# Order of the GpSimd set-up memsets and residual adds, with their waits, in a fused attention and expert layer

A Trainium2 kernel in raw Bass, reviewed for correctness before it was run.

## The reference

~~~python
import numpy as np
import jax
import jax.numpy as jnp
def _softmax(x, axis=-1):
    return jax.nn.softmax(x, axis=axis)
def _gelu(x):
    return jax.nn.gelu(x, approximate=True)
def _silu(x):
    return jax.nn.silu(x)
def _sigmoid(x):
    return jax.nn.sigmoid(x)
def _layernorm(x, axis=-1, eps=1e-05):
    m = jnp.mean(x, axis=axis, keepdims=True)
    v = jnp.var(x, axis=axis, keepdims=True)
    return (x - m) / jnp.sqrt(v + eps)
def _scatter_add(tgt, idx, src, axis=0):
    return tgt.at[idx].add(src)
def _segment_sum(src, seg, n):
    return jax.ops.segment_sum(src, seg, n)
kernel_name = 'mk_prb_d1_jaxref_r8_7d2753'
def setup_inputs(seed: int=0):
    np.random.seed(seed)
    _w = jnp.asarray
    def _L0_attn_setup():
        import jax, jax.numpy as jnp
        import numpy as np
        N_HEADS = 16
        key = jax.random.key(seed)
        ks = jax.random.split(key, 9)
        B, S, D = (2, 256, 256)
        s = 0.02
        return {'X': jax.random.normal(ks[0], (B, S, D), jnp.float32), 'Wq': jax.random.normal(ks[1], (D, D), jnp.float32) * s, 'bq': jax.random.normal(ks[2], (D,), jnp.float32) * s, 'Wk': jax.random.normal(ks[3], (D, D), jnp.float32) * s, 'bk': jax.random.normal(ks[4], (D,), jnp.float32) * s, 'Wv': jax.random.normal(ks[5], (D, D), jnp.float32) * s, 'bv': jax.random.normal(ks[6], (D,), jnp.float32) * s, 'Wo': jax.random.normal(ks[7], (D, D), jnp.float32) * s, 'bo': jax.random.normal(ks[8], (D,), jnp.float32) * s}
    _L0_attn_in = _L0_attn_setup()
    def _L0_ffn_setup():
        import jax, jax.numpy as jnp
        import numpy as np
        RANK = 64
        SCALING = 1.0 / RANK
        TEMPERATURE = 1.0
        key = jax.random.key(seed)
        k_x, k_a, k_b, k_w = jax.random.split(key, 4)
        B_, S, D = (4, 256, 256)
        E, R, O = (8, RANK, 256)
        x = jax.random.normal(k_x, (B_, S, D), dtype=jnp.float32)
        A = jax.random.normal(k_a, (E, R, D), dtype=jnp.float32) * (1.0 / np.sqrt(D))
        Bw = jax.random.normal(k_b, (E, O, R), dtype=jnp.float32) * 0.02
        Wr = jax.random.normal(k_w, (E, D), dtype=jnp.float32) * (1.0 / np.sqrt(D))
        br = jnp.zeros((E,), dtype=jnp.float32)
        return {'x': x, 'A': A, 'B': Bw, 'Wr': Wr, 'br': br}
    _L0_ffn_in = _L0_ffn_setup()
    _d = {'L0_attn_X': _L0_attn_in['X'], 'L0_attn_Wq': _L0_attn_in['Wq'], 'L0_attn_bq': _L0_attn_in['bq'], 'L0_attn_Wk': _L0_attn_in['Wk'], 'L0_attn_bk': _L0_attn_in['bk'], 'L0_attn_Wv': _L0_attn_in['Wv'], 'L0_attn_bv': _L0_attn_in['bv'], 'L0_attn_Wo': _L0_attn_in['Wo'], 'L0_attn_bo': _L0_attn_in['bo'], 'L0_ffn_A': _L0_ffn_in['A'], 'L0_ffn_B': _L0_ffn_in['B'], 'L0_ffn_Wr': _L0_ffn_in['Wr'], 'L0_ffn_br': _L0_ffn_in['br']}
    _x0 = _d['L0_attn_X']
    _d['L0_attn_X'] = jax.random.normal(jax.random.fold_in(jax.random.key(seed), 1), (1, 1024, 256), dtype=_x0.dtype)
    del _x0
    return _d
def reference(L0_attn_X, L0_attn_Wq, L0_attn_bq, L0_attn_Wk, L0_attn_bk, L0_attn_Wv, L0_attn_bv, L0_attn_Wo, L0_attn_bo, L0_ffn_A, L0_ffn_B, L0_ffn_Wr, L0_ffn_br):
    def _L0_attn_ref(X, Wq, bq, Wk, bk, Wv, bv, Wo, bo):
        import jax, jax.numpy as jnp
        import numpy as np
        N_HEADS = 16
        B, S, D = X.shape
        H = N_HEADS
        d_head = D // H
        scale = jnp.asarray(1.0 / np.sqrt(np.sqrt(d_head)), X.dtype)
        Q = (X @ Wq.T + bq).reshape(B, S, H, d_head) * scale
        K = (X @ Wk.T + bk).reshape(B, S, H, d_head) * scale
        V = (X @ Wv.T + bv).reshape(B, S, H, d_head)
        scores = jnp.einsum('bqhd,bkhd->bhqk', Q, K)
        causal = jnp.tril(jnp.ones((S, S), bool))
        scores = jnp.where(causal[None, None], scores, -jnp.inf)
        attn = jax.nn.softmax(scores.astype(jnp.float32), axis=-1).astype(X.dtype)
        out = jnp.einsum('bhqk,bkhd->bqhd', attn, V).reshape(B, S, D)
        return out @ Wo.T + bo
    def _L0_ffn_ref(x, A, B, Wr, br):
        import jax, jax.numpy as jnp
        import numpy as np
        RANK = 64
        SCALING = 1.0 / RANK
        TEMPERATURE = 1.0
        batch, seq, d = x.shape
        E, out_dim = (B.shape[0], B.shape[1])
        x_flat = x.reshape(-1, d)
        logits = (x_flat @ Wr.T + br) / TEMPERATURE
        probs = jax.nn.softmax(logits, axis=-1)
        expert_idx = jnp.argmax(probs, axis=-1)
        expert_weight = jnp.max(probs, axis=-1)
        h = jnp.einsum('nd,erd->ner', x_flat, A)
        y = jnp.einsum('ner,eor->neo', h, B) * SCALING
        sel = jnp.take_along_axis(y, expert_idx[:, None, None], axis=1)[:, 0, :]
        out_flat = sel * expert_weight[:, None]
        return out_flat.reshape(batch, seq, out_dim)
    x = L0_attn_X
    xn = _layernorm(x, axis=-1)
    x = x + _L0_attn_ref(xn, L0_attn_Wq, L0_attn_bq, L0_attn_Wk, L0_attn_bk, L0_attn_Wv, L0_attn_bv, L0_attn_Wo, L0_attn_bo) + _L0_ffn_ref(xn, L0_ffn_A, L0_ffn_B, L0_ffn_Wr, L0_ffn_br)
    return x
_drawn_inputs = setup_inputs
def setup_inputs(seed=0):
    import zlib
    import numpy as np
    out = dict(_drawn_inputs(seed))
    spreads = {'L0_ffn_br': (0.0, 2.0)}
    factors = {'L0_attn_Wq': 8.0,
     'L0_attn_bq': 8.0,
     'L0_attn_Wk': 8.0,
     'L0_attn_bk': 64.0,
     'L0_attn_Wv': 6.465,
     'L0_attn_bv': 8.0,
     'L0_attn_Wo': 5.095,
     'L0_attn_bo': 7.977,
     'L0_ffn_A': 8.0,
     'L0_ffn_B': 8.0,
     'L0_ffn_Wr': 8.0}
    for name, (base, spread) in spreads.items():
        noise = np.random.default_rng([zlib.crc32(name.encode()), seed]).standard_normal(out[name].shape)
        drawn = base * np.exp(spread * noise) if base else spread * noise
        out[name] = jnp.asarray(drawn.astype(out[name].dtype))
    for name, factor in factors.items():
        out[name] = (out[name] * factor).astype(out[name].dtype)
    return out
~~~

## The kernel before

This version failed with a data race:

~~~text
RaceCondition: Serialization hazard (Pool instruction with Q7 core 6 writing SBUF partitions 96-111 then Pool instruction with Q7 core 0 writing SBUF partitions 96-111): the earlier instruction is Pool instruction #18 and engine Pool is only synchronized with Pool instructions through #8 when the current instruction issues; two Q7 cores both reading, or both writing, the same 16 SBUF partitions at the same time can corrupt data and hang the Pool engine (seen on trn2 hardware). Make the Pool engine wait for the earlier instruction's completion before it issues the current one.
Earlier instruction:
I-169 :  PL Memset out=[dt.float32@prio_set+7:[[8, 128], [1, 1]]] mode=Const constant=1065353216  update:S[s_prio]++1
Current instruction:
I-170 :  PL Memset out=[dt.bfloat16@k_stack_set+1572864:[[16384, 2], [1, 16384]]] mode=Const constant=16256  update:S[s_kone]++1
~~~

~~~python
from contextlib import ExitStack
import concourse.bass as bass
from concourse import mybir
F32 = mybir.dt.float32
BF16 = mybir.dt.bfloat16
ALU = mybir.AluOpType
ACT = mybir.ActivationFunctionType
AX = mybir.AxisListType
P = 128
LOW = -3.0e38
EPS = 1e-5
def layer_kernel(nc, X, Wq, bq, Wk, bk, Wv, bv, Wo, bo, A, B, Wr, br, out):
    _, S, D = X.shape
    E, R, _ = A.shape
    H = 16
    DH = D // H
    SCALE = DH ** -0.25
    T = S // P
    C = D // P
    ER = E * R
    ERC = ER // P
    HALF = S // 2
    HB = HALF // P
    G = 4
    PARTS = 6
    KR = PARTS * DH
    MR = KR + 2
    VW = 32
    NP = 3
    LAG = 2
    units = [(0, 0), (0, 1), (1, 1), (2, 1), (3, 1), (1, 0), (2, 0), (3, 0)]
    NU = len(units)
    steps = [(u, kb) for u, (g, j) in enumerate(units) for kb in range(HB * (j + 1))]
    NS = len(steps)
    first_step = [min(s for s in range(NS) if steps[s][0] == u) for u in range(NU)]
    last_step = [max(s for s in range(NS) if steps[s][0] == u) for u in range(NU)]
    diagonal = [kb >= HB * units[u][1] for u, kb in steps]
    hidden_before = [sum(diagonal[:s]) for s in range(NS + 1)]
    mx_tiles = []
    for u, (g, j) in enumerate(units):
        for qb in range(HB * j, HB * j + HB):
            for h in range(G):
                if j:
                    mx_tiles.append((u, qb, h, 0, HALF))
                mx_tiles.append((u, qb, h, HALF * j, P * (qb - HB * j + 1)))
    mx_end = [max(i for i, t in enumerate(mx_tiles) if t[0] == u) + 1 for u in range(NU)]
    DUE = 3
    PRE = 44
    def mx_by(s):
        for u in range(1, NU):
            due = first_step[u] - DUE
            if s < due:
                s0 = first_step[u - 1] - DUE if u > 1 else -1
                n0 = mx_end[u - 1] if u > 1 else PRE
                return n0 + (mx_end[u] - n0) * (s - s0) // (due - s0)
        return mx_end[-1]
    fills = [("wk", 0), ("wq", 0), ("x", 0), ("x", 1), ("kq", 0), ("kq", 1), ("x", 2), ("x", 3),
             ("kq", 2), ("kq", 3), ("wr", 0), ("lg", 0), ("wv", 0)] \
        + [("at", c) for c in range(C)] + [("kq", i) for i in range(4, 8)] \
        + [("v", i) for i in range(T // 2)] + [("bt", i) for i in range(2)] + [("wo", 0)]
    NB = 4
    for t in range(T + 2):
        if t < T:
            fills.append(("h", t))
        if 1 <= t <= T:
            fills.append(("ht", t - 1))
        if t >= 2:
            fills.append(("y", t - 2))
    reader = {"wk": "act", "wq": "act", "x": "act", "kq": "act", "wr": "act", "lg": "dve", "wv": "act",
              "at": "act", "v": "dve", "bt": "act", "wo": "act", "h": "dve", "ht": "act", "y": "dve"}
    def read_by(i):
        who = reader[fills[i][0]]
        return who, sum(reader[f[0]] == who for f in fills[:i + 1])
    at_fill = {f: i for i, f in enumerate(fills)}
    pe_jobs = []
    done = 0
    n_h = at_fill[("h", 0)]
    for i, f in enumerate(fills):
        pe_jobs.append(("fill", (f,)))
        share = PRE * (i + 1 - n_h) // (len(fills) - n_h)
        while i >= n_h and done < share:
            pe_jobs.append(("mx", (done,)))
            done += 1
        if f == ("y", 4):
            assert done >= mx_end[0]
            pe_jobs.append(("m", (0,)))
    END = NS + 8
    turn_at = {last_step[u] + 3: u for u in range(NU)}
    m_at = {first_step[u] - DUE + 1: u for u in range(1, NU)}
    hT_at, out_at = {}, {}
    for n, u in enumerate((4, NU - 1)):
        tail = 0 if u == NU - 1 else 1
        for i in range(2):
            hT_at.setdefault(last_step[u] + 3 + tail * (1 + i), []).append(2 * n + i)
            out_at.setdefault(last_step[u] + 3 + tail * (3 + i), []).append(2 * n + i)
    for s in range(END):
        if s < NS:
            pe_jobs.append(("st", (s,)))
        while done < mx_by(s):
            pe_jobs.append(("mx", (done,)))
            done += 1
        if s in m_at:
            pe_jobs.append(("m", (m_at[s],)))
        if LAG <= s < NS + LAG:
            pe_jobs.append(("pv", (s - LAG,)))
        if s in turn_at:
            pe_jobs.append(("turn", (turn_at[s],)))
        for n in hT_at.get(s, []):
            pe_jobs.append(("hT", (n,)))
        for n in out_at.get(s, []):
            pe_jobs.append(("out", (n,)))
    assert done == len(mx_tiles)
    misc_uses = [(w, k[0]) for w, k in pe_jobs if w in ("m", "turn", "hT") or (w == "out" and k[0] < 2)]
    dve_jobs = []
    for w, k in pe_jobs:
        if w == "fill":
            what, i = k[0]
            if what == "kq":
                dve_jobs.append(("cut", (i,)))
            elif what == "lg":
                dve_jobs.append(("lg", ()))
            elif what in ("v", "h", "y"):
                dve_jobs.append((what, (i,)))
            if k[0] == ("kq", 5):
                dve_jobs.append(("choice", ()))
        elif w in ("mx", "out"):
            dve_jobs.append((w, k))
        elif w == "turn":
            dve_jobs.append(("norm", k))
    act_jobs = {}
    for at, u in m_at.items():
        act_jobs.setdefault(at + 1, []).append(("m", u))
    for u in range(NU):
        act_jobs.setdefault(last_step[u] + 3, []).append(("acc", u))
    for at, ns in hT_at.items():
        act_jobs.setdefault(at + 1, []).extend(("hT", n) for n in ns)
    kq_items = [(w, c, j) for c in range(C) for j in range(2) for w in ("k", "q")]
    with ExitStack() as ctx:
        def sb(name, shape, dt=F32):
            return ctx.enter_context(nc.sbuf_tensor(name, shape, dt))
        def sem(name):
            return ctx.enter_context(nc.semaphore(name))
        x_sb = sb("x_sb", [P, T, D])
        xn_sb = sb("xn_sb", [P, T, D])
        xnT = sb("xnT", [P, C, S])
        w_raw = {n: sb(f"{n}_raw", [P, C, D]) for n in ("wk", "wq", "wv", "wo")}
        w_T = {n: sb(f"{n}_T", [P, C, D]) for n in ("wk", "wq", "wv", "wo")}
        a_raw = sb("a_raw", [P, ERC, D])
        a_T = sb("a_T", [P, C, ER])
        b_raw = sb("b_raw", [P, C, E, R])
        b_T = sb("b_T", [P, ERC, D])
        wr_raw = sb("wr_raw", [E, D])
        wr_T = sb("wr_T", [P, C, E])
        bias_k = sb("bias_k", [P, C])
        bias_q = sb("bias_q", [P, C])
        half_bias = {"k": sb("half_bk", [P, C]), "q": sb("half_bq", [P, C])}
        bv_all = sb("bv_all", [P, D])
        bo_all = sb("bo_all", [P, D])
        br_all = sb("br_all", [P, E])
        ident = sb("ident", [P, P])
        ident_bf = sb("ident_bf", [P, P], BF16)
        causal = sb("causal", [P, HALF])
        prio = sb("prio", [P, E])
        stats = sb("stats", [P, T, 6])
        mv = sb("mv", [P, T, 2])
        veps = sb("veps", [P, T])
        std = sb("std", [P, T])
        rstd = sb("rstd", [P, T])
        nmr = sb("nmr", [P, T])
        full = sb("full", [P, 2, HALF])
        rest = sb("rest", [P, 2, HALF])
        NPT = 4
        parts = sb("parts", [P, NPT, 3, HALF], BF16)
        stack = {"k": sb("k_stack", [P, H, S], BF16), "q": sb("q_stack", [P, H, S], BF16)}
        v_aug = sb("v_aug", [P, T, H, VW])
        prob = sb("prob", [P, NP, G, HALF])
        heads = xn_sb
        hm = sb("hm", [P, 2, ER])
        hmT = sb("hmT", [P, 2, ERC, P])
        acc_sb = hm
        headsT = hmT[:].rearrange("p b q n -> p b (q n)")
        masked = sb("masked", [P, HALF])
        pm = sb("pm", [P, 2, 2, G, HB])
        mpart = sb("mpart", [P, 2, HB, 2, G], BF16)
        mrow = sb("mrow", [2 * G, 2, HALF], BF16)
        rsum = sb("rsum", [P, HB, G])
        lg = sb("lg", [P, T, E])
        ex = sb("ex", [P, T, E])
        cand = sb("cand", [P, T, E])
        onehot = sb("onehot", [P, T, E])
        r1 = sb("r1", [P, T])
        r2 = sb("r2", [P, T])
        r3 = sb("r3", [P, T])
        wgt = sb("wgt", [P, T])
        bank = [ctx.enter_context(nc.psum_tensor(f"bank{i}", [P, 512], F32)) for i in range(4)]
        mx_bank = bank[0:2]
        acc_bank = bank[2]
        misc = bank[3]
        def out_bank(n):
            return misc if n < 2 else mx_bank[n - 2]
        st = [ctx.enter_context(nc.psum_tensor(f"st{i}", [P, 2, 512], F32)) for i in range(2)]
        fill_bank = [st[0][:, 0, :], st[0][:, 1, :], st[1][:, 0, :], st[1][:, 1, :]]
        scratch = nc.dram_tensor("stack_scratch", (2 * C * 2, H // C, DH, PARTS, HALF), BF16, kind="Internal").ap()
        l_x = [sem(f"l_x{j}") for j in range(2)]
        l_w = {n: sem(f"l_{n}") for n in ("wk", "wq", "wv", "wo", "a", "b", "wr")}
        l_bkq = sem("l_bkq")
        l_bv = sem("l_bv")
        l_bo = sem("l_bo")
        l_br = sem("l_br")
        s_ident0 = sem("s_ident0")
        s_ident = sem("s_ident")
        s_const0 = sem("s_const0")
        s_causal = sem("s_causal")
        s_prio = sem("s_prio")
        s_vone = sem("s_vone")
        s_kone = sem("s_kone")
        s_veps = sem("s_veps")
        s_std = sem("s_std")
        s_nmr = sem("s_nmr")
        s_xn = sem("s_xn")
        s_bias = sem("s_bias")
        s_xb = sem("s_xb")
        filled = sem("filled")
        read_act = sem("read_act")
        read_dve = sem("read_dve")
        freed = {"act": read_act, "dve": read_dve}
        s_part1 = sem("s_part1")
        s_parts = sem("s_parts")
        s_scr = [sem(f"s_scr{i}") for i in range(8)]
        s_stack = [sem(f"s_stack{i}") for i in range(8)]
        s_lm = sem("s_lm")
        s_ex = sem("s_ex")
        dve_chain = sem("dve_chain")
        mx_ready = sem("mx_ready")
        mx_taken = sem("mx_taken")
        m_split = sem("m_split")
        m_turned = sem("m_turned")
        m_row = sem("m_row")
        m_there = [sem(f"m_there{u}") for u in range(NU)]
        st_ready = sem("st_ready")
        exp_done = sem("exp_done")
        hidden = sem("hidden")
        pv_done = sem("pv_done")
        acc_taken = sem("acc_taken")
        acc_turned = sem("acc_turned")
        heads_there = sem("heads_there")
        hT_ready = sem("hT_ready")
        hT_taken = sem("hT_taken")
        o_ready = sem("o_ready")
        o_there = sem("o_there")
        s_out = sem("s_out")
        block = ctx.enter_context(nc.Block())
        xin = X.rearrange("b (t p) c -> p (b t) c", p=P)
        xout = out.rearrange("b (t p) c -> p (b t) c", p=P)
        @block.sync
        def _(sp):
            sp.dma_start(x_sb[:, 0:HB, :], xin[:, 0:HB, :]).then_inc(l_x[0], 16)
            for n, w in (("wk", Wk), ("wq", Wq)):
                sp.dma_start(w_raw[n][:], w.rearrange("(a p) c -> p a c", p=P)).then_inc(l_w[n], 16)
            sp.dma_start(bias_k[:], bk.rearrange("(a p) -> p a", p=P), allow_slow_non_contiguous=True).then_inc(l_bkq, 16)
            sp.dma_start(bias_q[:], bq.rearrange("(a p) -> p a", p=P), allow_slow_non_contiguous=True).then_inc(l_bkq, 16)
            sp.dma_start(x_sb[:, HB:T, :], xin[:, HB:T, :]).then_inc(l_x[1], 16)
            sp.dma_start(wr_raw[:], Wr).then_inc(l_w["wr"], 16)
            sp.dma_start(br_all[:], br.partition_broadcast(P)).then_inc(l_br, 16)
            sp.dma_start(w_raw["wv"][:], Wv.rearrange("(a p) c -> p a c", p=P)).then_inc(l_w["wv"], 16)
            sp.dma_start(a_raw[:], A.rearrange("e r c -> (e r) c").rearrange("(a p) c -> p a c", p=P))\
              .then_inc(l_w["a"], 16)
            sp.dma_start(bv_all[:], bv.partition_broadcast(P)).then_inc(l_bv, 16)
            sp.dma_start(bo_all[:], bo.partition_broadcast(P)).then_inc(l_bo, 16)
            for a in range(C):
                sp.dma_start(b_raw[:, a], B[:, a * P:(a + 1) * P, :].rearrange("e p r -> p e r"))\
                  .then_inc(l_w["b"], 16)
            sp.dma_start(w_raw["wo"][:], Wo.rearrange("(a p) c -> p a c", p=P)).then_inc(l_w["wo"], 16)
            for i, (w, c, j) in enumerate(kq_items):
                sp.wait_ge(s_parts, i + 1)
                to = scratch[i].rearrange("h d s n -> (h d) s n")
                src = parts[:, i % NPT]
                runs = ((0, 0, 3), (3, 0, 2), (5, 0, 1)) if w == "q" else None
                if w == "q":
                    for s0, p0, n in runs:
                        sp.dma_start(to[:, s0:s0 + n, :], src[:, p0:p0 + n, :]).then_inc(s_scr[i], 16)
                else:
                    for s0, p0, n in ((0, 0, 3), (3, 1, 2), (5, 2, 1)):
                        sp.dma_start(to[:, s0:s0 + n, :],
                                     src[:, p0:p0 + 1, :].broadcast_to([P, n, HALF]))\
                          .then_inc(s_scr[i], 16)
                sp.wait_ge(s_scr[i], 48)
                sp.dma_start(stack[w][0:KR, c * 8:c * 8 + 8, j * HALF:(j + 1) * HALF],
                             scratch[i].rearrange("h d s n -> (d s) h n")).then_inc(s_stack[i], 16)
            for u, (g, j) in enumerate(units):
                sp.wait_ge(m_row, u + 1)
                for k in range(2):
                    sp.dma_start(stack["q"][KR + k:KR + k + 1, g * G:g * G + G, j * HALF:(j + 1) * HALF],
                                 mrow[k * G:(k + 1) * G, u % 2, :]).then_inc(m_there[u], 16)
            for n in range(4):
                sp.wait_ge(o_there, n + 1)
                t = (1 - n // 2) * HB + 2 * (n % 2)
                sp.dma_start(xout[:, t:t + 2, :], x_sb[:, t:t + 2, :]).then_inc(s_out, 16)
            sp.wait_ge(s_out, 16 * T // 2)
        @block.gpsimd
        def _(pool):
            nc.gpsimd.memset(ident[:], 0.0).then_inc(s_ident0, 1)
            pool.wait_ge(s_ident0, 1)
            nc.gpsimd.affine_select(out=ident[:], in_=ident[:], compare_op=ALU.not_equal, fill=1.0, base=0,
                                    pattern=[[-1, P]], channel_multiplier=1).then_inc(s_ident, 1)
            nc.gpsimd.memset(causal[:], 0.0).then_inc(s_const0, 1)
            pool.wait_ge(s_ident, 1)
            nc.gpsimd.tensor_copy(ident_bf[:], ident[:]).then_inc(s_ident, 1)
            pool.wait_ge(s_const0, 1)
            nc.gpsimd.affine_select(out=causal[:], in_=causal[:], compare_op=ALU.is_ge, fill=LOW,
                                    base=HALF - P, pattern=[[-1, HALF]], channel_multiplier=1)\
              .then_inc(s_causal, 1)
            for e in range(E):
                last = nc.gpsimd.memset(prio[:, e:e + 1], float(E - e))
            last.then_inc(s_prio, 1)
            nc.gpsimd.memset(stack["k"][KR:MR, :, :], 1.0).then_inc(s_kone, 1)
            nc.gpsimd.memset(v_aug[:, :, :, DH:VW], 0.0).then_inc(s_vone, 1)
            pool.wait_ge(s_vone, 1)
            nc.gpsimd.memset(v_aug[:, :, :, DH:DH + 1], 1.0).then_inc(s_vone, 1)
            pool.wait_ge(l_bo, 16)
            pool.wait_ge(s_xn, T)
            for t in range(T):
                last = nc.gpsimd.tensor_tensor(x_sb[:, t, :], x_sb[:, t, :], bo_all[:], ALU.add)
                last.then_inc(s_xb, 1)
            for s, (u, kb) in enumerate(steps):
                if diagonal[s]:
                    pool.wait_ge(exp_done, 2 * s + 2)
                    seen = prob[:, s % NP, :, 0:P]
                    nc.gpsimd.affine_select(out=seen, in_=seen, compare_op=ALU.is_ge, fill=0.0, base=0,
                                            pattern=[[0, G], [1, P]], channel_multiplier=-1)\
                      .then_inc(hidden, 1)
        @block.scalar
        def _(act):
            def take(f):
                act.wait_ge(filled, at_fill[f] + 1)
                return fill_bank[at_fill[f] % NB]
            def copy_fill(f, dst):
                nc.scalar.copy(dst, take(f)[:, 0:dst.free_size()]).then_inc(read_act, 1)
            def std_of(j):
                act.wait_ge(s_veps, j + 1)
                nc.scalar.activation(std[:, j * HB:(j + 1) * HB], veps[:, j * HB:(j + 1) * HB], ACT.Sqrt)\
                  .then_inc(s_std, 1)
            def keys_queries(i):
                w, c, j = kq_items[i]
                src = take(("kq", i))
                if i >= 2:
                    act.wait_ge(s_parts, i - 1)
                if i >= NPT:
                    act.wait_ge(s_scr[i - NPT], 48)
                nc.scalar.activation(full[:, i % 2, :], src, ACT.Identity, bias=half_bias[w][:, c:c + 1],
                                     scale=SCALE)
                nc.scalar.activation(parts[:, i % NPT, 0, :], src, ACT.Identity,
                                     bias=half_bias[w][:, c:c + 1], scale=SCALE).then_inc(read_act, 1)
            def maximum_rows(u):
                act.wait_ge(m_turned, u + 1)
                if u >= 2:
                    act.wait_ge(m_there[u - 2], 32)
                nc.scalar.copy(mrow[:, u % 2, :], misc[0:2 * G, 0:HALF // 2].bitcast(BF16)).then_inc(m_row, 1)
            std_of(0)
            for f in fills:
                what, i = f
                if f == ("x", 2):
                    std_of(1)
                if f == ("kq", 0):
                    act.wait_ge(s_bias, 1)
                if reader[what] != "act":
                    continue
                if what in ("wk", "wq", "wv", "wo"):
                    copy_fill(f, w_T[what][:].rearrange("p c n -> p (c n)"))
                elif what == "x":
                    c, j = i % 2, i // 2
                    copy_fill(f, xnT[:, c, j * HALF:(j + 1) * HALF])
                elif what == "kq":
                    keys_queries(i)
                elif what == "wr":
                    copy_fill(f, wr_T[:].rearrange("p c n -> p (c n)"))
                elif what == "at":
                    copy_fill(f, a_T[:, i, :])
                elif what == "bt":
                    copy_fill(f, b_T[:, 2 * i:2 * i + 2, :].rearrange("p c n -> p (c n)"))
                elif what == "ht":
                    if i >= 2:
                        act.wait_ge(filled, at_fill[("y", i - 2)] + 1)
                    copy_fill(f, hmT[:, i % 2].rearrange("p c n -> p (c n)"))
                if f == ("wv", 0):
                    act.wait_ge(s_lm, 1)
                    nc.scalar.activation(ex[:], lg[:], ACT.Exp).then_inc(s_ex, 1)
                if f == ("ht", 4):
                    maximum_rows(0)
            def accumulators(u):
                act.wait_ge(pv_done, last_step[u] + 1)
                if u >= 2:
                    act.wait_ge(acc_turned, u - 1)
                nc.scalar.copy(acc_sb[:, u % 2, :], acc_bank[:]).then_inc(acc_taken, 1)
            def heads_turned(n):
                act.wait_ge(hT_ready, n + 1)
                if n >= C:
                    act.wait_ge(o_ready, C)
                nc.scalar.copy(headsT[:, n % C, :], misc[:]).then_inc(hT_taken, 1)
            for s in range(END + 2):
                for what, k in act_jobs.get(s, []):
                    {"m": maximum_rows, "acc": accumulators, "hT": heads_turned}[what](k)
                if s < NS:
                    u, kb = steps[s]
                    w = HALF - P * max(0, kb - HB * units[u][1])
                    for hp in range(2):
                        act.wait_ge(st_ready, 2 * s + hp + 1)
                        if s >= NP:
                            act.wait_ge(pv_done, s - NP + 1)
                        nc.scalar.activation(prob[:, s % NP, 2 * hp:2 * hp + 2, 0:w], st[hp][:, :, 0:w], ACT.Exp)\
                          .then_inc(exp_done, 1)
        @block.vector
        def _(dve):
            chain = [0]
            def link(ins):
                chain[0] += 1
                ins.then_inc(dve_chain, 1)
                dve.wait_ge(dve_chain, chain[0])
            def take(f):
                dve.wait_ge(filled, at_fill[f] + 1)
                return fill_bank[at_fill[f] % NB]
            for j in range(2):
                dve.wait_ge(l_x[j], 16)
                ts = range(j * HB, (j + 1) * HB)
                r = slice(j * HB, (j + 1) * HB)
                for t in ts:
                    last = nc.vector.bn_stats(stats[:, t, :], x_sb[:, t, :])
                link(last)
                for t in ts:
                    last = nc.vector.bn_aggr(mv[:, t, :], stats[:, t, :])
                link(last)
                nc.vector.tensor_scalar_add(veps[:, r], mv[:, r, 1], EPS).then_inc(s_veps, 1)
                dve.wait_ge(s_std, j + 1)
                link(nc.vector.reciprocal(rstd[:, r], std[:, r]))
                link(nc.vector.scalar_tensor_tensor(nmr[:, r], mv[:, r, 0], -1.0, rstd[:, r], ALU.mult, ALU.mult))
                for t in ts:
                    nc.vector.tensor_scalar(xn_sb[:, t, :], x_sb[:, t, :], rstd[:, t:t + 1], nmr[:, t:t + 1],
                                            ALU.mult, ALU.add).then_inc(s_xn, 1)
                if j == 0:
                    dve.wait_ge(l_bkq, 32)
                    nc.vector.tensor_scalar_mul(half_bias["k"][:], bias_k[:], SCALE)
                    nc.vector.tensor_scalar_mul(half_bias["q"][:], bias_q[:], SCALE).then_inc(s_bias, 1)
            def cut(i):
                slot = parts[:, i % NPT]
                dve.wait_ge(read_act, read_by(at_fill[("kq", i)])[1])
                link(nc.vector.tensor_tensor(rest[:, i % 2, :], full[:, i % 2, :], slot[:, 0, :], ALU.subtract))
                link(nc.vector.tensor_copy(slot[:, 1, :], rest[:, i % 2, :]))
                nc.vector.tensor_tensor(slot[:, 2, :], rest[:, i % 2, :], slot[:, 1, :], ALU.subtract)\
                  .then_inc(s_parts, 1)
            def router_logits():
                src = take(("lg", 0))[:, 0:T * E].rearrange("p (t e) -> p t e", e=E)
                dve.wait_ge(l_br, 16)
                nc.vector.tensor_tensor(lg[:], src, br_all[:].unsqueeze(1).broadcast_to([P, T, E]), ALU.add)\
                  .then_inc(read_dve, 1)
                dve.wait_ge(read_dve, read_by(at_fill[("lg", 0)])[1])
                link(nc.vector.reduce_max(r1[:], lg[:], AX.X))
                nc.vector.tensor_tensor(lg[:], lg[:], r1[:].unsqueeze(2).broadcast_to([P, T, E]), ALU.subtract)\
                  .then_inc(s_lm, 1)
            def router_choice():
                dve.wait_ge(s_ex, 1)
                dve.wait_ge(s_prio, 1)
                def each(r):
                    return r[:].unsqueeze(2).broadcast_to([P, T, E])
                link(nc.vector.reduce_sum(r1[:], ex[:], AX.X))
                link(nc.vector.reciprocal(r2[:], r1[:]))
                link(nc.vector.tensor_tensor(ex[:], ex[:], each(r2), ALU.mult))
                link(nc.vector.reduce_max(r3[:], ex[:], AX.X))
                nc.vector.tensor_scalar_mul(wgt[:], r3[:], 1.0 / R)
                link(nc.vector.tensor_tensor(cand[:], ex[:], each(r3), ALU.is_equal))
                link(nc.vector.tensor_tensor(cand[:], cand[:], prio[:].unsqueeze(1).broadcast_to([P, T, E]),
                                             ALU.mult))
                link(nc.vector.reduce_max(r1[:], cand[:], AX.X))
                link(nc.vector.tensor_tensor(onehot[:], cand[:], each(r1), ALU.is_equal))
            def values(i):
                src = take(("v", i)).rearrange("p (t h d) -> p t h d", t=2, d=DH)
                if i == 0:
                    dve.wait_ge(l_bv, 16)
                nc.vector.tensor_tensor(
                    v_aug[:, 2 * i:2 * i + 2, :, 0:DH], src,
                    bv_all[:].rearrange("p (h d) -> p h d", d=DH).unsqueeze(1).broadcast_to([P, 2, H, DH]),
                    ALU.add).then_inc(read_dve, 1)
            def chosen_rows(t):
                src = take(("h", t)).rearrange("p (e r) -> p e r", e=E)
                if t >= 2:
                    dve.wait_ge(filled, at_fill[("ht", t - 2)] + 1)
                nc.vector.tensor_tensor(hm[:, t % 2, :].rearrange("p (e r) -> p e r", e=E), src,
                                        onehot[:, t, :].unsqueeze(2).broadcast_to([P, E, R]), ALU.mult)\
                  .then_inc(read_dve, 1)
            def expert_out(t):
                src = take(("y", t))[:, 0:D]
                dve.wait_ge(s_xb, t + 1)
                nc.vector.scalar_tensor_tensor(x_sb[:, t, :], src, wgt[:, t:t + 1], x_sb[:, t, :], ALU.mult, ALU.add)\
                  .then_inc(read_dve, 1)
            def maximum(i):
                u, qb, h, k0, w = mx_tiles[i]
                j = units[u][1]
                dve.wait_ge(mx_ready, i + 1)
                src = mx_bank[i % 2]
                b = qb - HB * j
                if j and k0 == 0:
                    nc.vector.reduce_max(pm[:, u % 2, 0, h, b:b + 1], src[:, 0:w], AX.X).then_inc(mx_taken, 1)
                else:
                    nc.vector.tensor_tensor_reduce(
                        out=masked[:, 0:w], in0=src[:, 0:w], in1=causal[:, HALF - w:HALF], scale=1.0, scalar=LOW,
                        op0=ALU.add, op1=ALU.max, accum_out=pm[:, u % 2, 1, h, b:b + 1]).then_inc(mx_taken, 1)
                if i + 1 == mx_end[u]:
                    dve.wait_ge(mx_taken, i + 1)
                    m = pm[:, u % 2, 1]
                    if j:
                        link(nc.vector.tensor_tensor(m, pm[:, u % 2, 0], m, ALU.max))
                    if u >= 2:
                        dve.wait_ge(m_turned, u - 1)
                    part = [mpart[:, u % 2, :, k, :].rearrange("p b h -> p h b") for k in range(2)]
                    link(nc.vector.tensor_scalar_mul(part[0], m, -1.0))
                    nc.vector.scalar_tensor_tensor(part[1], m, -1.0, part[0],
                                                   ALU.mult, ALU.subtract).then_inc(m_split, 1)
            def normalise(u):
                g, j = units[u]
                dve.wait_ge(acc_turned, u + 1)
                src = misc[:].rearrange("p (b h w) -> p b h w", b=HB, h=G)
                link(nc.vector.reciprocal(rsum[:], src[:, :, :, DH]))
                nc.vector.tensor_tensor(
                    heads[:, j * HB:(j + 1) * HB, g * G * DH:(g + 1) * G * DH].rearrange("p b (h d) -> p b h d", h=G),
                    src[:, :, :, 0:DH], rsum[:].unsqueeze(3).broadcast_to([P, HB, G, DH]), ALU.mult)\
                  .then_inc(heads_there, 1)
            def result(n):
                j = 1 - n // 2
                t = j * HB + 2 * (n % 2)
                dve.wait_ge(o_ready, n + 1)
                rows = x_sb[:, t:t + 2, :]
                nc.vector.tensor_tensor(rows, out_bank(n)[:].rearrange("p (t c) -> p t c", t=2), rows, ALU.add)\
                  .then_inc(o_there, 1)
            for what, k in dve_jobs:
                {"cut": cut, "lg": router_logits, "choice": router_choice, "v": values, "h": chosen_rows,
                 "y": expert_out, "mx": maximum, "norm": normalise, "out": result}[what](*k)
        @block.tensor
        def _(pe):
            def fill(f):
                i = at_fill[f]
                if i >= NB:
                    who, n = read_by(i - NB)
                    pe.wait_ge(freed[who], n)
                return fill_bank[i % NB]
            def turn(f, pairs):
                dst = fill(f)
                for k, (src, n) in enumerate(pairs):
                    last = nc.tensor.transpose(dst[:, k * n:k * n + n], src, ident[0:n, 0:n])
                last.then_inc(filled, 1)
            def read(f):
                who, n = read_by(at_fill[f])
                pe.wait_ge(freed[who], n)
            def do_fill(f):
                what, i = f
                if what in ("wk", "wq", "wv", "wo"):
                    pe.wait_ge(l_w[what], 16)
                    if f == fills[0]:
                        pe.wait_ge(s_ident, 1)
                    turn(f, [(w_raw[what][:, a, c * P:(c + 1) * P], P) for c in range(C) for a in range(C)])
                elif what == "x":
                    c, j = i % 2, i // 2
                    pe.wait_ge(s_xn, (j + 1) * HB)
                    turn(f, [(xn_sb[:, t, c * P:(c + 1) * P], P) for t in range(j * HB, (j + 1) * HB)])
                elif what == "wr":
                    pe.wait_ge(l_w["wr"], 16)
                    turn(f, [(wr_raw[:, c * P:(c + 1) * P], E) for c in range(C)])
                elif what == "at":
                    pe.wait_ge(l_w["a"], 16)
                    turn(f, [(a_raw[:, a, i * P:(i + 1) * P], P) for a in range(ERC)])
                elif what == "bt":
                    pe.wait_ge(l_w["b"], 32)
                    turn(f, [(b_raw[:, a, 2 * q:2 * q + 2, :].rearrange("p e r -> p (e r)"), P)
                             for q in (2 * i, 2 * i + 1) for a in range(C)])
                elif what == "kq":
                    w, c, j = kq_items[i]
                    dst = fill(f)
                    read(("w" + w, 0))
                    read(("x", 2 * j + 1))
                    for k in range(C):
                        last = nc.tensor.matmul(dst, w_T["w" + w][:, k, c * P:(c + 1) * P],
                                                xnT[:, k, j * HALF:(j + 1) * HALF], start=k == 0, stop=k == C - 1)
                    last.then_inc(filled, 1)
                elif what == "lg":
                    dst = fill(f)
                    read(("wr", 0))
                    read(("x", 3))
                    for t in range(T):
                        for k in range(C):
                            last = nc.tensor.matmul(dst[:, t * E:(t + 1) * E], xnT[:, k, t * P:(t + 1) * P],
                                                    wr_T[:, k, :], start=k == 0, stop=k == C - 1)
                    last.then_inc(filled, 1)
                elif what == "v":
                    dst = fill(f)
                    read(("wv", 0))
                    for t in range(2):
                        for k in range(C):
                            last = nc.tensor.matmul(dst[:, t * D:(t + 1) * D],
                                                    xnT[:, k, (2 * i + t) * P:(2 * i + t + 1) * P],
                                                    w_T["wv"][:, k, :], start=k == 0, stop=k == C - 1)
                    last.then_inc(filled, 1)
                elif what == "h":
                    dst = fill(f)
                    read(("at", C - 1))
                    for k in range(C):
                        last = nc.tensor.matmul(dst, xnT[:, k, i * P:(i + 1) * P], a_T[:, k, :],
                                                start=k == 0, stop=k == C - 1)
                    last.then_inc(filled, 1)
                elif what == "ht":
                    read(("h", i))
                    turn(f, [(hm[:, i % 2, q * P:(q + 1) * P], P) for q in range(ERC)])
                elif what == "y":
                    dst = fill(f)
                    read(("ht", i))
                    if i == 0:
                        read(("bt", 1))
                    for q in range(ERC):
                        last = nc.tensor.matmul(dst[:, 0:D], hmT[:, i % 2, q, :], b_T[:, q, :],
                                                start=q == 0, stop=q == ERC - 1)
                    last.then_inc(filled, 1)
            def mx(i):
                u, qb, h, k0, w = mx_tiles[i]
                g, j = units[u]
                if i >= 2:
                    pe.wait_ge(mx_taken, i - 1)
                if i == 0 or mx_tiles[i - 1][0] != u:
                    for n, (wh, c, jj) in enumerate(kq_items):
                        if c == g // 2 and (jj == j or (jj < j and wh == "k")):
                            pe.wait_ge(s_stack[n], 16)
                hh = g * G + h
                nc.tensor.matmul(mx_bank[i % 2][:, 0:w], stack["q"][0:KR, hh, qb * P:(qb + 1) * P],
                                 stack["k"][0:KR, hh, k0:k0 + w], start=True, stop=True).then_inc(mx_ready, 1)
            def free_misc(n):
                if n == 0:
                    return
                what, k = misc_uses[n - 1]
                if what == "m":
                    pe.wait_ge(m_row, k + 1)
                elif what == "turn":
                    pe.wait_ge(heads_there, k + 1)
                elif what == "hT":
                    pe.wait_ge(hT_taken, k + 1)
                else:
                    pe.wait_ge(o_there, k + 1)
            def m_turn(u):
                free_misc(misc_uses.index(("m", u)))
                pe.wait_ge(m_split, u + 1)
                if u == 0:
                    pe.wait_ge(s_ident, 2)
                for b in range(HB):
                    last = nc.tensor.transpose(misc[0:2 * G, b * P // 2:(b + 1) * P // 2].bitcast(BF16),
                                               mpart[:, u % 2, b].rearrange("p k h -> p (k h)"), ident_bf[:])
                last.then_inc(m_turned, 1)
            def acc_turn(u):
                free_misc(misc_uses.index(("turn", u)))
                pe.wait_ge(acc_taken, u + 1)
                for b in range(HB):
                    last = nc.tensor.transpose(misc[:, b * P:(b + 1) * P], acc_sb[:, u % 2, b * P:(b + 1) * P],
                                               ident[:])
                last.then_inc(acc_turned, 1)
            def hT(n):
                free_misc(misc_uses.index(("hT", n)))
                j = 1 - n // C
                pe.wait_ge(heads_there, NU if j == 0 else 5)
                c = n % C
                for b in range(HB):
                    last = nc.tensor.transpose(misc[:, b * P:(b + 1) * P], heads[:, j * HB + b, c * P:(c + 1) * P],
                                               ident[:])
                last.then_inc(hT_ready, 1)
            def project(n):
                if ("out", n) in misc_uses:
                    free_misc(misc_uses.index(("out", n)))
                pe.wait_ge(hT_taken, 2 if n < 2 else 4)
                dst = out_bank(n)
                for b in range(2):
                    for c in range(C):
                        q = 2 * (n % 2) + b
                        last = nc.tensor.matmul(dst[:, b * D:(b + 1) * D], headsT[:, c, q * P:(q + 1) * P],
                                                w_T["wo"][:, c, :], start=c == 0, stop=c == C - 1)
                last.then_inc(o_ready, 1)
            def scores(s):
                u, kb = steps[s]
                g, j = units[u]
                q0 = max(HALF * j, kb * P)
                w = HALF * (j + 1) - q0
                if s == first_step[u]:
                    pe.wait_ge(m_there[u], 32)
                for hp in range(2):
                    if s >= 1:
                        pe.wait_ge(exp_done, 2 * (s - 1) + hp + 1)
                    for h in range(2):
                        hh = g * G + 2 * hp + h
                        last = nc.tensor.matmul(st[hp][:, h, 0:w], stack["k"][0:MR, hh, kb * P:(kb + 1) * P],
                                                stack["q"][0:MR, hh, q0:q0 + w], start=True, stop=True)
                    last.then_inc(st_ready, 1)
            def weigh(s):
                u, kb = steps[s]
                g, j = units[u]
                q0 = max(0, kb * P - HALF * j)
                pe.wait_ge(exp_done, 2 * s + 2)
                if diagonal[s]:
                    pe.wait_ge(hidden, hidden_before[s] + 1)
                if kb == 0 and u >= 1:
                    pe.wait_ge(acc_taken, u)
                for h in range(G):
                    last = nc.tensor.matmul(acc_bank[h * VW:(h + 1) * VW, q0:HALF], v_aug[:, kb, g * G + h, :],
                                            prob[:, s % NP, h, 0:HALF - q0], start=kb == 0, stop=s == last_step[u])
                last.then_inc(pv_done, 1)
            for what, k in pe_jobs:
                if what == "st" and k[0] == 0:
                    for i in range(len(fills) - NB, len(fills)):
                        who, n = read_by(i)
                        pe.wait_ge(freed[who], n)
                    pe.wait_ge(s_vone, 2)
                    pe.wait_ge(s_kone, 1)
                {"fill": do_fill, "mx": mx, "m": m_turn, "turn": acc_turn, "hT": hT, "out": project,
                 "st": scores, "pv": weigh}[what](*k)
INS = ["L0_attn_X", "L0_attn_Wq", "L0_attn_bq", "L0_attn_Wk", "L0_attn_bk", "L0_attn_Wv", "L0_attn_bv", "L0_attn_Wo",
       "L0_attn_bo", "L0_ffn_A", "L0_ffn_B", "L0_ffn_Wr", "L0_ffn_br"]
def kernel(**inputs):
    import numpy as np
    import concourse.bacc as bacc
    from concourse.bass_utils import run_bass_kernel_spmd
    nc = bacc.Bacc("TRN2", target_bir_lowering=False, num_devices=1)
    arrays, args = {}, []
    for name in INS:
        a = np.ascontiguousarray(inputs[name])
        arrays[f"in_{name}"] = a
        args.append(nc.dram_tensor(f"in_{name}", a.shape, mybir.dt.from_np(a.dtype), kind="ExternalInput").ap())
    args.append(nc.dram_tensor("out_dram", inputs["L0_attn_X"].shape, F32, kind="ExternalOutput").ap())
    layer_kernel(nc, *args)
    r = run_bass_kernel_spmd(nc, [arrays], core_ids=[0])
    return r.results[0]["out_dram"]
~~~

## The change

The two rows of ones under the stacked keys let the score matmul subtract each query's maximum, which arrives as two bf16 rows under the stacked queries. Their memset starts at partition 96, so Q7 core 0 writes the partitions that core 6 writes in the Pool instructions that span all 128 partitions, and the memset must be ordered against those. The change moves it behind the eight residual adds, waits for those adds first, and waits for the memset before the causal selects start. The rest of the layer is unchanged.

~~~diff
--- before.py
+++ after.py
@@ -312,17 +312,19 @@
               .then_inc(s_causal, 1)
             for e in range(E):
                 last = nc.gpsimd.memset(prio[:, e:e + 1], float(E - e))
             last.then_inc(s_prio, 1)
-            nc.gpsimd.memset(stack["k"][KR:MR, :, :], 1.0).then_inc(s_kone, 1)
             nc.gpsimd.memset(v_aug[:, :, :, DH:VW], 0.0).then_inc(s_vone, 1)
             pool.wait_ge(s_vone, 1)
             nc.gpsimd.memset(v_aug[:, :, :, DH:DH + 1], 1.0).then_inc(s_vone, 1)
             pool.wait_ge(l_bo, 16)
             pool.wait_ge(s_xn, T)
             for t in range(T):
                 last = nc.gpsimd.tensor_tensor(x_sb[:, t, :], x_sb[:, t, :], bo_all[:], ALU.add)
                 last.then_inc(s_xb, 1)
+            pool.wait_ge(s_xb, T)
+            nc.gpsimd.memset(stack["k"][KR:MR, :, :], 1.0).then_inc(s_kone, 1)
+            pool.wait_ge(s_kone, 1)
             for s, (u, kb) in enumerate(steps):
                 if diagonal[s]:
                     pool.wait_ge(exp_done, 2 * s + 2)
                     seen = prob[:, s % NP, :, 0:P]
~~~

## The check

The check is the build for the chip, then a run in the instruction-level simulator with its race detector on. The run must end, and the outputs must be finite and agree with the reference within bounds. The ways it can end:

A. it passes
B. a data race: two accesses to the same memory (SBUF, PSUM or DRAM) that nothing orders, a PSUM bank conflict among them
C. a semaphore race: a wait that different increments can meet, or an increment or clear that is not ordered with a wait and can change what the wait sees
D. deadlock or hang: instructions wait on each other for ever, whether the build finds the cycle, the simulator stops, or the run times out
E. NaN or inf turns up in an output or on the way
F. wrong values: finite, but they differ from the reference by more than the check allows
G. a read of memory that was never written or still holds another tile's data, or an access out of bounds
H. the build refuses the kernel: no space, an operand or instruction that the hardware rules do not allow, or a check of the builder such as low-precision accumulation
I. the chip stops the program with an error

## The review, before the run

**Pool stream (the changed area).** The earlier report counts Pool synchronisation as "through #8". That number matches `memset(causal)`, the instruction that `wait_ge(s_const0, 1)` covers. A wait on one Pool completion therefore covers all earlier Pool instructions.
- Before the memset: `pool.wait_ge(s_xb, T)` needs 8. The loop gives exactly 8 increments, all from Pool, and the eighth comes from the instruction just ahead. Prio, `v_aug` and the adds are all covered.
- After the memset: `pool.wait_ge(s_kone, 1)` precedes every `affine_select` on `prob`.
- All other Pool instructions start at partition 0, so each core keeps its own 16 partitions. The Trainium skill's "GPSIMD Engine Reference" asks for a completion wait of this kind where a Pool instruction reads partitions that a different core wrote in the preceding Pool instruction.

**New dependency.** `s_kone` now follows `l_bo`, `s_xn` = 8 and the adds. PE needs it only before `scores(0)`; `mx` reads rows `0:KR`. The adds wait on nothing later than layer norm, so no cycle forms. DMAs write `stack["k"]` rows 0–95 only, so the memset overlaps nothing.

**`causal`.** Nobody waits on `s_causal`. DVE waits on `s_prio` in `router_choice`, before any `maximum`. The prio memsets follow the causal select on Pool, so the read is ordered.

**Fills.** There are 50 fills over four banks. Each waits for the reader of fill i-4, and `read_by` matches the program order of ACT and DVE. ACT stops after `ht` 4 for `m_turned`. PE reaches `m` 0 after `y` 4 needing only ACT reads already made.

**Key and query parts.** Slots are reused after `s_scr[i - NPT]` reaches 48 (three DMAs of 16). `full` waits on `s_parts`. The `scratch` write and read are separated by the same 48. The six runs give k0(q0+q1+q2)+k1(q0+q1)+k2q0.

**Maxima.** There are 192 tiles; `mx_end` is 16, 48, 80, 112, 144, 160, 176, 192. `pm` is read after `mx_taken`. `mpart` waits on `m_turned`, `mrow` on `m_there` = 32. The causal slice keeps column c ≤ p+w-128, which is right.

**`misc`.** The tight spots are steps 38 and 42.
- At 38, `turn` 4 needs `m_row` ≥ 7, which ACT gives at its step 39. ACT first needs `acc` 4 (`pv` 35, issued at 37) and exp 38 (`st` 38, already issued).
- At 42, `turn` 5 needs `m_row` 8. ACT gets there after `acc` 5 and exp 42.
- Both resolve. `out` 2 and 3 use `mx_bank`, whose readers are covered by the earlier `m_split` ≥ 8.

**Softmax and accumulation.** `prob` has three slots; exp s waits for `pv` s-3. `hidden` receives 32 increments for 32 diagonal steps. Each head accumulates in its own 32-partition quadrant, which the skill's "PSUM — Partial Sum Buffer" page says is independent. `kb` 0 covers all 512 columns, and `acc_taken` guards reuse.

**Aliases.** `acc_sb`/`hm`, `headsT`/`hmT` and `heads`/`xn_sb` are each rewritten only after a wait that covers the last PE read.

**Uninitialised reads.** All 32 `v_aug` columns are written. Key rows 96–97 come from the memset. Query rows 96–97 are written per unit before its first score.

**Numerics.** Masked cells pass through exp before being zeroed. Scores have a spread near 7, so the excess over the visible maximum should stay well below 88. The row sum includes the maximum's own term, about 1. The bf16 residue in the maximum cancels in the division.

**Output.** Four DMAs give 64, which equals `16 * T // 2`.

**Least trusted.** `masked` is rewritten by successive DVE instructions with no completion wait between them. It is never read and one engine writes it in order, so it should not count as a race. Also, the earlier run stopped very early, so most of the schedule rests on reading alone. The same instructions already built.

A 0.81, B 0.08, C 0.01, D 0.03, E 0.01, F 0.03, G 0.01, H 0.01, I 0.01

Forecast: A.

## The result

The version failed with a data race.

~~~text
RaceCondition: Single-core race (core 0)
WRITE(masked) without proper synchronization with prior op WRITE(masked) which is DVE instruction #74, but this WRITE is only synchronized with DVE instructions through #72.
Prior Instruction I-810 : DVE TENSOR_TENSOR_REDUCE_ADD_MAX wait:S[mx_ready]>=1 out=[dt.float32@masked_set:[[512, 128], [1, 128]], dt.float32@pm_set+16:[[64, 128], [1, 1]]] in=[dt.float32@bank0_set:[[512, 128], [1, 128]], dt.float32@causal_set+384:[[512, 128], [1, 128]], -300000000000000000000000000000000000000, 1] isa_opcode=174 verify=True op_name=TENSOR_TENSOR_REDUCE_ADD_MAX rd1_en=True subdim=0 shape=CustomDveShape.TTSS imm2=0.0 row=1 perf_max=0 stateful=False 
Current Instruction I-814 : DVE TENSOR_TENSOR_REDUCE_ADD_MAX wait:S[mx_ready]>=2 out=[dt.float32@masked_set:[[512, 128], [1, 128]], dt.float32@pm_set+20:[[64, 128], [1, 1]]] in=[dt.float32@bank1_set:[[512, 128], [1, 128]], dt.float32@causal_set+384:[[512, 128], [1, 128]], -300000000000000000000000000000000000000, 1] isa_opcode=174 verify=True op_name=TENSOR_TENSOR_REDUCE_ADD_MAX rd1_en=True subdim=0 shape=CustomDveShape.TTSS imm2=0.0 row=1 perf_max=0 stateful=False 
~~~

## The repair

A later version passed the same check. Against the failing version:

~~~diff
--- before.py
+++ after.py
@@ -179,7 +179,7 @@
         hmT = sb("hmT", [P, 2, ERC, P])
         acc_sb = hm
         headsT = hmT[:].rearrange("p b q n -> p b (q n)")
-        masked = sb("masked", [P, HALF])
+        masked = sb("masked", [P, 2, HALF], BF16)
         pm = sb("pm", [P, 2, 2, G, HB])
         mpart = sb("mpart", [P, 2, HB, 2, G], BF16)
         mrow = sb("mrow", [2 * G, 2, HALF], BF16)
@@ -503,7 +503,7 @@
                     nc.vector.reduce_max(pm[:, u % 2, 0, h, b:b + 1], src[:, 0:w], AX.X).then_inc(mx_taken, 1)
                 else:
                     nc.vector.tensor_tensor_reduce(
-                        out=masked[:, 0:w], in0=src[:, 0:w], in1=causal[:, HALF - w:HALF], scale=1.0, scalar=LOW,
+                        out=masked[:, i % 2, 0:w], in0=src[:, 0:w], in1=causal[:, HALF - w:HALF], scale=1.0, scalar=LOW,
                         op0=ALU.add, op1=ALU.max, accum_out=pm[:, u % 2, 1, h, b:b + 1]).then_inc(mx_taken, 1)
                 if i + 1 == mx_end[u]:
                     dve.wait_ge(mx_taken, i + 1)
~~~

## Which parts matter

Each of these was run through the same check:

- only the part of the repair at lines 182 to 182 (from `masked = sb("masked", [P, HALF])`) of the failing version: was refused by the build ("IndexError: slice (Some(0), Some(128), None) for dimension 1 is out of range [0, 2] for [128, 2, 512] /   line 731, in kernel: layer_kernel(nc, *args) /   line 414, in layer_kernel: @block.vector")
- only the part of the repair at lines 506 to 506 (from `out=masked[:, 0:w], in0=src[:, 0:w], in1=causal[:, HALF - w:HALF], sca`) of the failing version: was refused by the build ("IndexError: too many indices for AP: access pattern is 2-dimensional, but 3 were indexed /   line 731, in kernel: layer_kernel(nc, *args) /   line 414, in layer_kernel: @block.vector")

## Why

**The fault.** `masked = sb("masked", [P, HALF])` is a single buffer. Every causal tile writes it from column 0 with `out=masked[:, 0:w]`, and where adjacent tiles of a unit are both causal, nothing in the handshake orders one tile's write before the next tile's.

The real result of the instruction goes to `accum_out`, at a different address in `pm` for each tile of a unit. `masked` only receives the elementwise output, and no line reads it.

**The order of events.** The handshake around `maximum` is two deep, to match the two banks `bank0` and `bank1`.
- PE waits `pe.wait_ge(mx_taken, i - 1)` only when `i >= 2`.
- DVE waits `dve.wait_ge(mx_ready, i + 1)`.
- So when DVE starts tile i, it knows through PE that tile i-2 has finished. This handshake tells it nothing of tile i-1.

The printed waits `mx_ready>=1` and `mx_ready>=2` are tiles 0 and 1 of unit 0. They read bank0 and bank1 with w = 128, and they write `pm` at +16 and +20 (h = 0 and h = 1). Both write `masked` from column 0.

**The instruction numbers.** DVE instructions ahead of `chosen_rows(0)`, summed by kind (in the stream, the logits and the choice fall between cuts):

| Part | Count | Running total |
|---|---|---|
| Layer norm, two halves with the bias scaling | 32 | 32 |
| Eight cuts | 24 | 56 |
| Router logits | 3 | 59 |
| Router choice | 9 | 68 |
| Four `values` | 4 | 72 |

`chosen_rows(0)` is then #73, `maximum(0)` #74, `chosen_rows(1)` #75 and `maximum(1)` #76.

PE's fill `("h", 0)` is number 26 and waits for the reader of fill 22, which is `("v", 3)`, DVE #72. No PE wait between there and `mx(1)` covers #73 or #74. That gives the tool's "synchronized with DVE instructions through #72" against a prior write at #74.

**Relation to the change.** The diff touches only the Pool stream. The `masked` lines were already in the earlier version, whose run ended first on the Pool hazard. The repair keeps the Pool edit and passes, so that edit did its job.

**Which tiles are exposed.** The units with j = 0 are u = 0, 5, 6 and 7, where adjacent tiles both write `masked`. With j = 1, each head has a `reduce_max` tile first, so `masked` writes lie two tiles apart and are ordered. Unit ends are fenced by `dve.wait_ge(mx_taken, i + 1)`.

**The repair.** The second slot in `masked` together with the index `i % 2` removes the fault. Slot i % 2 is next written by tile i+2 at the earliest, and PE's `mx(i + 2)` waits for `mx_taken` of i+1, which covers tile i. This is a real order for every pair of writes to the same bytes, so it cures the race the report names. No output value depended on it.

The change to `BF16` does not create any order. Two BF16 slots of 512 take 2,048 bytes per partition, the same as one F32 slot. Since `masked` is never read, its precision does not matter.

**The runs of parts.** Each line alone is refused with an IndexError, because shape and index must change together. They show that coupling and say nothing about the race.

**Not settled.** Two F32 slots, and a `dve.wait_ge(mx_taken, i)` before each causal tile with the old buffer, were not run.

## On a chip

Probably only the checker objects: both writes come from one engine, no line reads `masked`, and the maxima land at separate `pm` addresses, so either final content of `masked` is harmless. This rests on the code; no run on a chip is shown. The Trainium skill's page "VectorE: DVE Perf Modes" warns that the drain after a Vector instruction does not make a following read of its output safe, so the same missing wait would matter if anything read `masked`.

## The review in hindsight

The review named the right buffer under "Least trusted" and even stated that there is "no completion wait between them". It then dismissed it: "It is never read and one engine writes it in order, so it should not count as a race." It gave B 0.08 and forecast A.

The unchecked assumption was that the checker accepts program order within one engine for two writes. The code argued against that. Pool's two overlapping `v_aug` memsets are separated by `pool.wait_ge(s_vone, 1)`, a wait by an engine on its own write. On DVE, the in-place rewrite of `cand` is wrapped in `link`, and the rewrite of `lg` waits on `read_dve`. `masked` stood out as a rewrite that relied on queue order.

The count was also within reach. The review worked through `mx_end` and the `pm` and `mpart` waits, but did not set the two-deep `mx_taken` wait against the one-deep `masked`. Tile 1 has no `mx_taken` wait at all.

Its reading of the Pool change was right, since the passing version keeps that edit. Its remark that the earlier run stopped very early was right as well, and should have raised the weight on old, never-reached code.

## What to carry to other kernels

Count the slots of every output an instruction writes, a throwaway elementwise output included, against the depth of the handshake around it: a two-deep handshake does not by itself order adjacent writes to a one-slot buffer. In a kernel with hand-written semaphores, this race detector wants a completion order between two Vector-engine writes to the same bytes, even though one engine issues both and nothing reads them. When a change clears an early race, treat the code behind that point as unchecked, since the first report says nothing about it.
